# A change to a kernel

A Trainium2 kernel in raw Bass. Each change is traced through the code before it is run; then its result is given, and at the end why.

## The inputs

From the reference program:

~~~python
kernel_name = 'mk_hybrid_d1_jaxref_r4_156df9'
~~~

The reference program's inputs, by name, type and shape:

~~~text
L0_attn_a_x: float32 [2, 2048, 256]
L0_attn_a_Wq: float32 [16, 256, 16]
L0_attn_a_Wk: float32 [16, 256, 16]
L0_attn_a_Wv: float32 [16, 256, 16]
L0_attn_b_in_proj_w: float32 [8, 1024, 256]
L0_attn_b_conv_w: float32 [8, 512, 1, 4]
L0_attn_b_conv_b: float32 [8, 512]
L0_attn_b_out_proj_w: float32 [8, 256, 512]
L0_attn_b_router_w1: float32 [128, 256]
L0_attn_b_router_w2: float32 [8, 128]
L0_ffn_weight: float32 [256, 256]
~~~

## The kernel

This version passes the check below. Parts that the changes do not touch are left out, as marked.

~~~python
from contextlib import ExitStack
import numpy as np
import concourse.bass as bass
from concourse import mybir
F32 = mybir.dt.float32
F32R = mybir.dt.float32r
BF16 = mybir.dt.bfloat16
F16 = mybir.dt.float16
ALU = mybir.AluOpType
ACT = mybir.ActivationFunctionType
AX = mybir.AxisListType
P = 128
# ... lines 13 to 15 left out
SBLK = TOK // 512
# ... lines 17 to 63 left out
        self.normed, self.transposed, self.set = sem("norm_normed"), sem("norm_transposed"), sem("norm_set")
# ... lines 65 to 68 left out
class Norm:
# ... lines 70 to 123 left out
    def apply(self, eng, i, on_act=False):
        self.apply_ready(eng, i)
        for t in range(4):
            ins = self.apply_tile(eng, i, t, on_act)
        ins.then_inc(self.b.normed, 1)
# ... lines 129 to 187 left out
    by = env["raw_taps"][:, par] if job < X_JOBS else ones
# ... lines 189 to 195 left out
def phase_project(nc, env, consts, x, wq_t, wk_t, wv_t, wf_t, qk_parts):
    with ExitStack() as ctx:
# ... lines 198 to 218 left out
        norm = Norm(env, "pj", 0)
# ... lines 220 to 222 left out
        with nc.Block() as block:
# ... lines 224 to 250 left out
            def _(act):
                act.wait_ge(loaded_w, 48)
                act.activation(w_hi[:], w_raw[:], ACT.Copy).then_inc(w_hi_done, 1)
                norm.apply(act, 0, True)
                norm.high(act, 0)
                norm.apply(act, 1, True)
# ... lines 257 to 264 left out
                for i in range(SBLK):
# ... lines 266 to 274 left out
                    if i + 2 < SBLK:
                        norm.apply(act, i + 2, True)
# ... lines 277 to 368 left out
NORM_AHEAD = {66: [("moments", 0, 0), ("moments", 0, 1)], 67: [("moments", 0, 2), ("moments", 0, 3), ("root", 0, 0, 4)],
              68: [("moments", 0, 4), ("moments", 0, 5)], 69: [("moments", 0, 6), ("root", 0, 4, 3)],
              72: [("apply", 0, 0)], 74: [("apply", 0, 1)]}
# ... lines 372 to 381 left out
    out, pending, wait = [], None, 0
# ... lines 383 to 428 left out
        before = 2 if mine else 3
# ... lines 430 to 445 left out
def phase_attention(nc, env, qk_parts, max_rows, following, win_t, wout_t, taps_t):
    with ExitStack() as ctx:
# ... lines 448 to 498 left out
        with nc.Block() as block:
# ... lines 500 to 692 left out
            def _(dve):
# ... lines 694 to 697 left out
                    dve.tensor_reduce(mx[:, q % 2, qt, 2 * pair:2 * pair + 2, ch], ps_m[:, slot, :, 0:width],
                                      AX.X, ALU.max).then_inc(slot_read, 1)
                def negate(q, made):
                    dve.wait_ge(slot_read, made)
                    dve.tensor_reduce(nm[:], mx[:, q % 2, :, :, 0:q + 1], AX.X, ALU.max, negate=True)\
                       .then_inc(negated, 1)
                def fetch(slot, n, made):
                    dve.wait_ge(slot_made, made + 1)
                    dve.wait_ge(placed, n + 1)
                    dve.tensor_copy(lift_row[QK_ROWS:S_ROWS, :], slot_b[slot][QK_ROWS:S_ROWS, :]).then_inc(slot_read, 1)
                def place(b, q, made):
                    dve.wait_ge(slot_read, made)
                    dve.tensor_copy(qb[b][QK_ROWS:S_ROWS, :, q * 512:(q + 1) * 512],
                                    lift_row[QK_ROWS:S_ROWS, :].unsqueeze(1).to_broadcast([MAX_ROWS, GRP, 512]))\
                       .then_inc(placed, 1)
                dve.sem_inc(placed, 1)
                k = n = through = 0
                for step in first_prologue:
                    kind, b, q = step[:3]
                    if kind == "max":
                        max_step(step, k % 2, k)
                    elif kind == "negate":
                        negate(q, k)
                    elif kind == "lift":
                        fetch(k % 2, n, k)
                        n += 1
                        through = k + 1
                    elif kind == "place":
                        place(b, q, through)
                    k += kind in SLOT_KINDS
                def turn(g, order, n_pro=n_pro, pro_lifts=pro_lifts):
                    k = n_lift = n_turn = through = 0
                    for step in order:
                        kind, b, q = step[:3]
                        made = g * n_slot + n_pro + k
                        tile0 = b * KTILES + q * 4
                        if kind == "max":
                            max_step(step, k % 2, made)
                        elif kind == "moments":
                            dve.wait_ge(added, g * n_block + q + 1)
                            following.moments(dve, q)
                        elif kind == "apply":
                            following.apply(dve, q)
                        elif kind == "negate":
                            negate(q, made)
                        elif kind == "lift":
                            fetch(k % 2, g * n_block + pro_lifts + n_lift, made)
                            n_lift += 1
                            through = k + 1
                        elif kind == "place":
                            place(b, q, g * n_slot + n_pro + through)
                        elif kind == "turn":
                            dve.wait_ge(slot_made, made + 1)
                            link = Chain(dve, turn_chain, g * n_block + n_turn)
                            o = ps_m[:, k % 2, 0].rearrange("p (t h d) -> p t h d", t=4, h=GRP)
                            link(dve.reciprocal(rden[:], o[:, :, :, DH]))
                            dve.tensor_tensor(gain[:], o[:, :, :, 0:DH],
                                              rden[:].unsqueeze(3).to_broadcast([P, 4, GRP, DH]), ALU.mult)\
                               .then_inc(slot_read, 1)
                            through = k + 1
                            n_turn += 1
                        elif kind == "add":
                            dve.wait_ge(slot_read, g * n_slot + n_pro + through)
                            r = res[:, tile0:tile0 + 4, bass.ts(g, GRP * DH)]
                            dve.tensor_tensor(r, r, gain[:].rearrange("p t h d -> p t (h d)"), ALU.add).then_inc(added, 1)
                        k += kind in SLOT_KINDS
                turn(0, first_order, first_pro, first_lifts)
                for g in range(1, NGRP - 1):
                    turn(g, loop_order)
                turn(NGRP - 1, final_order)
def load_expert(sp, env, e, conv_b):
    par = e % 2
    buf, loaded = env["w_buf"], env["w_loaded"][par]
    n = W_COLS // W_PIECES
    for k in range(W_PIECES):
        sp.dma_start(buf[:, par, k * n:(k + 1) * n].bitcast(F32), env["wexp"][e, :, k * n:(k + 1) * n])\
          .then_inc(loaded, 16)
    sp.dma_start(env["b_buf"][:, par], conv_b[e:e + 1].to_broadcast([P, INNER])).then_inc(loaded, 16)
def fetch_rows(pool, env, b):
    got, rows_g = env["got"], env["rows_g"]
    pool.indirect_dma_start(got[:, b % 2], None, env["xn_d"],
                            bass.IndirectOffsetOnAxis(rows_g[:, b:b + 1], 0)).then_inc(env["fetched"][b % 2], 16)
ROWS = PICKS * TILES
CHUNK = 16
TOTALS = EXPERTS + SBLK
def phase_middle(nc, env, norm, w1_t, w2_t, upper, prefix, conv_b):
    with ExitStack() as ctx:
        def sb(n, shape, dt=F32):
            return ctx.enter_context(nc.sbuf_tensor("rt_" + n, shape, dt))
        def ps(n, shape):
            return ctx.enter_context(nc.psum_tensor("rt_" + n, shape, F32))
        def sem(n):
            return env["sem"]("rt_" + n)
        ident, ones, res = env["ident"], env["ones"], env["res"]
        w_tern, scale = env["w_tern"], env["scale"]
        w1_raw = sb("w1_raw", [P, KC, RH])
        w1_hi = sb("w1_hi", [P, KC, RH], F32R)
        w1_lo = sb("w1_lo", [P, KC, RH], F32R)
        w2 = sb("w2", [P, EXPERTS])
        above, ones_b = sb("above", [P, P], BF16), sb("ones_b", [P, P], BF16)
        tiles_before = sb("tiles_before", [P, 2, TILES * EXPERTS + TOTALS], BF16)
        counts = sb("counts", [P, 2, P], BF16)
        zrow = sb("zrow", [P, EMB])
        rh = sb("rh", [P, 2, 512])
        lg = sb("lg", [P, TILES, EXPERTS])
        ex = env["ex"]
        idx = sb("idx", [P, TILES, EXPERTS])
        cand = sb("cand", [P, TILES, EXPERTS])
        pick = sb("pick", [P, PICKS, TILES, EXPERTS], BF16)
        both = sb("both", [P, TILES, EXPERTS])
        wide2 = rh[:, 0].rearrange("p (k t e) -> p k t e", k=PICKS, e=EXPERTS)
        m0, m1, m2 = sb("m0", [P, TILES]), sb("m1", [P, TILES]), sb("m2", [P, TILES])
        few = sb("few", [P, 3, EXPERTS])
        few_i = sb("few_i", [P, 2, EXPERTS], mybir.dt.int32)
        later, fewer = sb("later", [P, EXPERTS, EXPERTS]), sb("fewer", [P, EXPERTS, EXPERTS])
        blocks, base, incl = few[:, 0], few[:, 1], few[:, 2]
        pos = sb("pos", [P, TILES, EXPERTS])
        at = sb("at", [P, ROWS])
        spent = cand[:].bitcast(mybir.dt.int32).rearrange("p t e -> p (t e)")
        at_i = spent[:, 0:2 * ROWS].rearrange("p (k n) -> p k n", k=2)
        tok_i = spent[:, 0:2 * BLK_COLS].rearrange("p (k n) -> p k n", k=2)
        slot, blk, token = sb("slot", [P, ROWS], F16), sb("blk", [P, ROWS], F16), sb("token", [P, ROWS], F16)
        cols = sb("cols", [P, P, CHUNK], F16)
        numbers = sb("numbers", [P, BLK_COLS])
        spare = sb("spare", [P, 1])
        on_slot = env["got"][:].bitcast(F16).rearrange("p a (n r) -> p a n r", r=CHUNK)
        on_blk = sb("on_blk", [P, 2, BLK_COLS, CHUNK], F16)
        listed = sb("listed", [P, 6, BLK_COLS])
        owner = sb("owner", [P, BLK_COLS, EXPERTS])
        own = sb("own", [P, BLK_COLS])
        own_i = sb("own_i", [P, BLK_COLS], mybir.dt.int32)
        rows_g, rows_w, rows_s = env["rows_g"], env["rows_w"], env["rows_s"]
        need, side, upto, final = env["need"], env["side"], env["upto"], env["final"]
        last_i = sb("last_i", [P, SBLK], mybir.dt.int32)
        loaded, w1_hi_done, w1_lo_done = sem("loaded"), sem("w1_hi"), sem("w1_lo")
        made, added, silu_done, logit = sem("made"), sem("added"), sem("silu"), sem("logit")
        norm.place(sb, ps, 2, made)
        ps_f = ps("ps_f", [P, 4, EMB])
        ps_r = ps("ps_r", [P, 512])
        ps_l = ps("ps_l", [P, TILES, EXPERTS])
        ps_c = norm.ps_t[:, 0, 0, 0:2 * P].rearrange("p (h n) -> p h n", h=2)
        ps_k, ps_n = norm.ps_t[:, 0, 1, 0:TILES * EXPERTS], norm.ps_t[:, 1, 0, 0:TOTALS]
        ps_s = ps_f[:, 2:4].rearrange("p a n -> p (a n)")
        shifted, exp_done = sem("shifted"), sem("exp")
        chain, idx_done, zeroed = sem("chain"), sem("idx"), sem("zeroed")
        xn_stored, res_stored, w_stored = [sem(f"xn_stored{j}") for j in range(XN_SLOTS)], env["res_stored"], env["w_stored"]
        picked, counted, counts_kept, ranked = sem("picked"), sem("counted"), sem("counts_kept"), sem("ranked")
        w_kept, chunks_made, summed, rows_listed = sem("w_kept"), sem("chunks_made"), sem("summed"), sem("rows_listed")
        chunks_used = sem("chunks_used")
        xn = env["norm"].xn
        with nc.Block() as block:
            @block.sync
            def _(sp):
                sp.dma_start(w1_raw[:], w1_t.rearrange("(c p) n -> p c n", p=P)).then_inc(loaded, 16)
                sp.dma_start(w2[:], w2_t).then_inc(loaded, 16)
                sp.dma_start(above[:], upper).then_inc(loaded, 16)
                sp.dma_start(tiles_before[:], prefix.rearrange("h p n -> p h n")).then_inc(loaded, 16)
                load_expert(sp, env, 0, conv_b)
                xn_d, res_d = env["xn_d"], env["res_d"]
                sp.wait_ge(zeroed, 1)
                for b in range(BATCH):
                    sp.dma_start(xn_d[b * (PAD + SEQ):b * (PAD + SEQ) + PAD, :], zrow[0:PAD, :]).then_inc(res_stored, 16)
                sp.dma_start(res_d[TOK:TOK + P, :], zrow[:]).then_inc(res_stored, 16)
                rv = res_d[0:TOK, :].rearrange("(n p) d -> p n d", p=P)
                for i in range(SBLK):
                    n = norm.base + SBLK + i
# ... lines 864 to 904 left out
            def _(act):
# ... lines 906 to 910 left out
                norm.apply(act, 2, True)
# ... lines 912 to 914 left out
                for n in range(2 * SBLK):
                    if n + 3 < 2 * SBLK:
# ... lines 917 to 919 left out
                        norm.apply(act, n + 3, True)
# ... lines 921 to 1088 left out
def phase_mixture(nc, env, norm, conv_b, out):
    with ExitStack() as ctx:
        def sb(n, shape, dt=F32):
            return ctx.enter_context(nc.sbuf_tensor("mx_" + n, shape, dt))
        def ps(n, shape):
            return ctx.enter_context(nc.psum_tensor("mx_" + n, shape, F32))
        def sem(n):
            return env["sem"]("mx_" + n)
        ident, w_buf, b_buf = env["ident"], env["w_buf"], env["b_buf"]
        rows_g, rows_w, rows_s = env["rows_g"], env["rows_w"], env["rows_s"]
        need, side, upto, final = env["need"], env["side"], env["upto"], env["final"]
        res_d, w_d = env["res_d"], env["w_d"].rearrange("r (p a) -> (r p) a", a=1)
        NG = 2
        got = [env["got"][:, j] for j in range(NG)]
        w_slot = [sb(f"w_slot{j}", [P, 1]) for j in range(4)]
        h_hi = sb("h_hi", [P, 2, TAPS * KC, P], F32R)
        h_lo = sb("h_lo", [P, 2, TAPS * KC, P], F32R)
        x_in = sb("x_in", [P, INNER])
        x_act, z_act = sb("x_act", [P, 2, INNER]), sb("z_act", [P, 2, INNER])
        a_hi = sb("a_hi", [P, CCH, P], F32R)
        a_lo = sb("a_lo", [P, CCH, P], F32R)
        y = [sb(f"y{j}", [P, EMB]) for j in range(2)]
        ps_xz, ps_ho = ps("ps_xz", [P, 2, 2, INNER]), ps("ps_ho", [P, 4, 512])
        ps_x, ps_z = ps_xz[:, 0], ps_xz[:, 1]
        ps_h = ps_ho[:, 0:2].rearrange("p a (n t) -> p (a n) t", t=P)
        ps_a = ps_ho[:, 2].rearrange("p (n t) -> p n t", t=P)
        ps_y = ps_ho[:, 3].rearrange("p (a n) -> p a n", a=2)
        res, w_tern, scale = env["res"], env["w_tern"], env["scale"]
        ps_f = ps_ho[:].rearrange("p (k a) (b n) -> p k (a b) n", k=2, b=2)
        made, added, stored = sem("made"), sem("added"), sem("stored")
        loaded = [sem(f"loaded{n}") for n in range(SBLK)]
        norm.place(sb, ps, 2, made, 1, ps_xz, [h[:].rearrange("p a (c t) n -> p a c (t n)", c=KC) for h in (h_hi, h_lo)])
        fetched = env["fetched"]
        w_got, w_ready, done = [sem(f"w_got{j}") for j in range(4)], sem("w_ready"), sem("done")
        turned, h_high, h_low = sem("turned"), sem("h_high"), sem("h_low")
        x_made, z_made, biased, x_silu, z_silu = sem("x_made"), sem("z_made"), sem("biased"), sem("x_silu"), sem("z_silu")
        gated, a_turned, a_high, a_low = sem("gated"), sem("a_turned"), sem("a_high"), sem("a_low")
        y_out, y_added = sem("y_out"), sem("y_added")
        with nc.Block() as block:
            @block.sync
            def _(sp):
                sp.sem_inc(done, 1)
                for e in range(EXPERTS):
                    if e > 1:
                        sp.wait_ge(done, sp.value_load(upto[0:1, e - 2:e - 1], min_val=1, max_val=NBLK + 1))
                        load_expert(sp, env, e, conv_b)
                    sp.wait_ge(env["w_loaded"][e % 2], (e // 2 + 1) * W_DMAS * 16)
                    sp.sem_inc(w_ready, 1)
                rv = res_d[0:TOK, :].rearrange("(n p) d -> p n d", p=P)
                for i in range(SBLK):
                    sp.wait_ge(y_added, sp.value_load(final[0:1, i:i + 1], min_val=16, max_val=NBLK * 16))
                    sp.dma_start(res[:, 4 * i:4 * i + 4, :], rv[:, 4 * i:4 * i + 4, :]).then_inc(loaded[i], 16)
                ov = out.rearrange("b (n p) d -> p (b n) d", p=P)
                for i in range(SBLK):
                    sp.wait_ge(added, i + 1)
                    sp.dma_start(ov[:, 4 * i:4 * i + 4, :], res[:, 4 * i:4 * i + 4, :]).then_inc(stored, 16)
                sp.wait_ge(stored, SBLK * 16)
            @block.gpsimd
            def _(pool):
                def fetch(b):
                    if b >= NG:
                        pool.wait_ge(turned, b - NG + 1)
                        fetch_rows(pool, env, b)
                    if b > 3:
                        pool.wait_ge(y_out, b - 3)
                    pool.indirect_dma_start(w_slot[b % 4][:], None, w_d,
                                            bass.IndirectOffsetOnAxis(rows_w[:, b:b + 1], 0)).then_inc(w_got[b % 4], 16)
                def spread(b):
                    pool.wait_ge(y_out, b + 1)
                    if b:
                        pool.wait_ge(y_added, b * 16)
                    pool.indirect_dma_start(res_d, bass.IndirectOffsetOnAxis(rows_s[:, b:b + 1], 0), y[b % 2][:], None,
                                            compute_op=ALU.add).then_inc(y_added, 16)
                pool.wait_ge(env["w_stored"], 16)
                for b in range(NG):
                    fetch(b)
                for b in range(NBLK):
                    if b + NG < NBLK:
                        fetch(b + NG)
                    if b > 1:
# ... lines 1169 to 1175 stand in the diff
            def _(pe):
                def turn(b):
                    pe.wait_ge(fetched[b % NG], (b // NG + 1) * 16)
                    if b:
                        pe.wait_ge(h_low, b)
                    for i in range(TAPS * KC):
                        ins = pe.transpose(ps_h[:, i], got[b % NG][:, i * P:(i + 1) * P], ident[:])
                    ins.then_inc(turned, 1)
                def product(out, h, w, col, first, last):
                    hi, lo = (w[:, bass.ds(k, PIECE)] for k in (col, col + PIECE))
                    for k, (a, z) in enumerate(((h_hi, hi), (h_hi, lo), (h_lo, hi))):
                        ins = pe.matmul(out, a[:, h[0], h[1]], z, start=first and k == 0, stop=last and k == 2)
                    return ins
                def gate_in(b, base):
                    pe.wait_ge(h_low, b + 1)
                    if b > 1:
                        pe.wait_ge(z_silu, b - 1)
                    for kc in range(KC):
                        ins = product(ps_z[:, b % 2], (b % 2, (TAPS - 1) * KC + kc), w_flat,
                                      base + (X_JOBS + kc) * 2 * PIECE, kc == 0, kc == KC - 1)
                    ins.then_inc(z_made, 1)
                def conv_in(b, base, part):
                    if b > 1 and part == 0:
                        pe.wait_ge(biased, b - 1)
                    for j in range(part * X_JOBS // 2, (part + 1) * X_JOBS // 2):
                        ins = product(ps_x[:, b % 2], (b % 2, j), w_flat, base + j * 2 * PIECE, j == 0, j == X_JOBS - 1)
                    if part == 1:
                        ins.then_inc(x_made, 1)
                def act_turn(b):
                    pe.wait_ge(gated, b + 1)
                    if b:
                        pe.wait_ge(a_low, b)
                    for c in range(CCH):
                        ins = pe.transpose(ps_a[:, c], x_act[:, b % 2, c * P:(c + 1) * P], ident[:])
                    ins.then_inc(a_turned, 1)
                def project_out(b, base):
                    pe.wait_ge(a_low, b + 1)
                    if b > 1:
                        pe.wait_ge(y_out, b - 1)
                    for c in range(CCH):
                        at = base + (X_JOBS + KC + c // 2) * 2 * PIECE + (c % 2) * EMB
                        hi, lo = (w_flat[:, bass.ds(k, EMB)] for k in (at, at + PIECE))
                        for k, (a, w) in enumerate(((a_hi, hi), (a_hi, lo), (a_lo, hi))):
                            ins = pe.matmul(ps_y[:, b % 2], a[:, c], w, start=(c == 0 and k == 0),
                                            stop=(c == CCH - 1 and k == 2))
                    ins.then_inc(done, 1)
                w_flat = w_buf[:].rearrange("p a n -> p (a n)")
                turn(0)
                base = None
                for b in range(NBLK + 1):
                    before, live = base, b < NBLK
                    if live:
                        ready = pe.value_load(need[0:1, b:b + 1], min_val=1, max_val=EXPERTS)
                        base = pe.value_load(side[0:1, b:b + 1], min_val=0, max_val=1) * W_COLS
                        pe.wait_ge(w_ready, ready)
                        gate_in(b, base)
                        conv_in(b, base, 0)
                    if b:
                        act_turn(b - 1)
                    if b + 1 < NBLK:
                        turn(b + 1)
                    if live:
                        conv_in(b, base, 1)
                    if b:
                        project_out(b - 1, before)
                pe.wait_ge(biased, NBLK)
                norm.turn(pe, 0)
                pe.wait_ge(z_silu, NBLK)
                pe.wait_ge(h_low, NBLK)
                for i in range(SBLK):
                    norm.wait_parts(pe, i)
                    if i == 1:
                        pe.wait_ge(a_low, NBLK)
                        pe.wait_ge(y_out, NBLK)
                    if i > 1:
                        pe.wait_ge(added, i - 1)
                    hi, lo = norm.xt_hi[:, i % 2], norm.xt_lo[:, i % 2]
                    for t in range(4):
                        parts = [(a, c) for c in range(KC) for a in (hi, lo)]
                        for k, (a, c) in enumerate(parts):
                            ins = pe.matmul(ps_f[:, i % 2, t], a[:, c, t * P:(t + 1) * P], w_tern[:, c],
                                            start=(k == 0), stop=(k == 2 * KC - 1))
                    ins.then_inc(made, 1)
                    for n in ((1, 2) if i == 0 else (i + 2,)):
                        if n < SBLK:
                            norm.turn(pe, n)
            @block.scalar
            def _(act):
                def high(b):
                    act.wait_ge(turned, b + 1)
                    if b > 1:
                        act.wait_ge(x_made, b - 1)
                    act.activation(h_hi[:, b % 2], ps_h, ACT.Copy).then_inc(h_high, 1)
                def evacuate(b):
                    act.wait_ge(done, b + 2)
                    act.wait_ge(w_got[b % 4], (b // 4 + 1) * 16)
                    if b > 1:
                        act.wait_ge(y_added, (b - 1) * 16)
                    act.activation(y[b % 2][:], ps_y[:, b % 2], ACT.Copy, scale=w_slot[b % 4][:, 0:1]).then_inc(y_out, 1)
                high(0)
                for b in range(NBLK + 2):
                    if 0 < b <= NBLK:
                        act.wait_ge(biased, b)
                        if b > 2:
                            act.wait_ge(a_turned, b - 2)
                        act.activation(x_act[:, (b - 1) % 2], x_in[:], ACT.Silu).then_inc(x_silu, 1)
                    if b > 1:
                        evacuate(b - 2)
                    if b < NBLK:
                        act.wait_ge(z_made, b + 1)
                        if b > 1:
                            act.wait_ge(gated, b - 1)
                        act.activation(z_act[:, b % 2], ps_z[:, b % 2], ACT.Silu).then_inc(z_silu, 1)
                    if 0 < b <= NBLK:
                        act.wait_ge(a_turned, b)
                        if b > 1:
                            act.wait_ge(done, b)
                        act.activation(a_hi[:], ps_a, ACT.Copy).then_inc(a_high, 1)
                    if b + 1 < NBLK:
                        high(b + 1)
# ... lines 1296 to 1306 stand in the diff
                    dve.wait_ge(h_high, b + 1)
                    if b > 1:
                        dve.wait_ge(x_made, b - 1)
                    dve.tensor_tensor(h_lo[:, b % 2], ps_h, h_hi[:, b % 2].bitcast(F32), ALU.subtract).then_inc(h_low, 1)
                low(0)
                for b in range(NBLK + 1):
                    if b:
                        base = dve.value_load(side[0:1, b - 1:b], min_val=0, max_val=1)
                        dve.wait_ge(x_made, b)
                        if b > 1:
                            dve.wait_ge(x_silu, b - 1)
                        bias = b_buf[:, bass.ds(base, 1), :].rearrange("p a n -> p (a n)")
                        dve.tensor_tensor(x_in[:], ps_x[:, (b - 1) % 2], bias, ALU.add).then_inc(biased, 1)
                        dve.wait_ge(x_silu, b)
                        dve.wait_ge(z_silu, b)
                        dve.tensor_tensor(x_act[:, (b - 1) % 2], x_act[:, (b - 1) % 2], z_act[:, (b - 1) % 2], ALU.mult)\
                           .then_inc(gated, 1)
                    if b:
                        dve.wait_ge(a_high, b)
                        if b > 1:
                            dve.wait_ge(done, b)
                        dve.tensor_tensor(a_lo[:], ps_a, a_hi[:].bitcast(F32), ALU.subtract).then_inc(a_low, 1)
                    if b + 1 < NBLK:
                        low(b + 1)
                for i in range(SBLK):
                    dve.wait_ge(loaded[i], 16)
                    norm.moments(dve, i)
                norm.low(dve, 0)
                for i in range(SBLK):
                    if i + 1 < SBLK:
                        norm.low(dve, i + 1)
                    dve.wait_ge(made, i + 1)
                    r = res[:, 4 * i:4 * i + 4, :]
                    dve.scalar_tensor_tensor(out=r, in0=ps_f[:, i % 2], scalar=scale[:, 0:1], in1=r,
                                             op0=ALU.mult, op1=ALU.add).then_inc(added, 1)
def transformer(nc, x, wq_t, wk_t, wv_t, win_t, taps_t, conv_b, wout_t, w1_t, w2_t, wf_t,
                identity, identity_b, mask_q, mask_k, max_rows, ones, upper, prefix, out):
    qk_parts = nc.dram_tensor("qk_parts", [2, 3, EMB, TOK], BF16, kind="Internal").ap()
    with ExitStack() as ctx:
        def keep(name, shape, dt=F32):
            return ctx.enter_context(nc.sbuf_tensor("sb_" + name, shape, dt))
        env = {"sem": lambda name: ctx.enter_context(nc.semaphore(name))}
        env["wexp"] = nc.dram_tensor("wexp", [EXPERTS, P, W_COLS], F32, kind="Internal").ap()
        env["xn_d"] = nc.dram_tensor("xn_d", [BATCH * (PAD + SEQ), EMB], F32, kind="Internal").ap()
        env["res_d"] = nc.dram_tensor("res_d", [TOK + P, EMB], F32, kind="Internal").ap()
        env["w_d"] = nc.dram_tensor("w_d", [P, TILES * EXPERTS], F32, kind="Internal").ap()
        consts = {"ident": (identity, F32, P), "ones": (ones, F32, P), "identb": (identity_b, BF16, P),
                  "mask_q": (mask_q, BF16, P), "mask_k": (mask_k, BF16, P)}
        for name, (_, dt, n) in consts.items():
            env[name] = keep(name, [P, n], dt)
        env["res"] = keep("res", [P, TILES, EMB])
        env["const_loaded"], env["const_dmas"] = env["sem"]("const_loaded"), len(consts)
        env["w_tern"], env["scale"] = keep("w_tern", [P, KC, EMB], F32R), keep("scale", [P, 1])
        env["norm"] = NormBuffers(env, keep)
        norm_mid, norm_last = Norm(env, "mid", SBLK), Norm(env, "last", 3 * SBLK)
        with ExitStack() as attention:
            def for_attention(name, shape, dt=F32):
                return attention.enter_context(nc.sbuf_tensor(name, shape, dt))
            env["v_all"] = for_attention("v_all", [P, TILES, HEADS, DH])
            for name in ("k", "q"):
                env[name] = [for_attention(f"at_{name}0", [S_ROWS, GRP, SEQ], BF16)]
            env["qk_loaded"] = [env["sem"](f"qk_loaded{b}") for b in range(BATCH)]
            env["stored"] = [env["sem"](f"qk_stored{j}") for j in range(2)]
            phase_project(nc, env, consts, x, wq_t, wk_t, wv_t, wf_t, qk_parts)
            env["raw"], env["raw_taps"] = (for_attention(n, [P, 2, PIECE]) for n in ("ex_raw", "ex_taps"))
            env["piece"] = for_attention("ex_piece", [P, PIECE])
            env["expanded"] = for_attention("ex_out", [P, 2, 2 * PIECE], F32R)
            for name in ("piece_loaded", "piece_stored"):
                env[name] = [env["sem"](f"{name}{j}") for j in range(2)]
            for name in ("piece_made", "piece_done"):
                env[name] = env["sem"](name)
            phase_attention(nc, env, qk_parts, max_rows, norm_mid, win_t, wout_t, taps_t)
        with ExitStack() as mixture:
            def for_mixture(name, shape, dt=F32):
                return mixture.enter_context(nc.sbuf_tensor(name, shape, dt))
            env["w_buf"] = for_mixture("w_buf", [P, 2, W_COLS], F32R)
            env["b_buf"] = for_mixture("b_buf", [P, 2, INNER])
            env["got"] = for_mixture("got", [P, 2, TAPS * EMB])
            env["ex"] = for_mixture("ex", [P, TILES, EXPERTS])
            env["fetched"] = [env["sem"](f"fetched{j}") for j in range(2)]
            for name in ("rows_g", "rows_w", "rows_s"):
                env[name] = for_mixture(name, [P, BLK_COLS], mybir.dt.uint32)
            for name, n in (("need", BLK_COLS), ("side", BLK_COLS), ("upto", EXPERTS), ("final", SBLK)):
                env[name] = for_mixture(name, [P, n], mybir.dt.int32)
            env["w_loaded"] = [env["sem"](f"w_loaded{j}") for j in range(2)]
            env["res_stored"], env["w_stored"] = env["sem"]("res_stored"), env["sem"]("w_stored")
            phase_middle(nc, env, norm_mid, w1_t, w2_t, upper, prefix, conv_b)
            phase_mixture(nc, env, norm_last, conv_b, out)
def kernel(L0_attn_a_x, L0_attn_a_Wq, L0_attn_a_Wk, L0_attn_a_Wv, L0_attn_b_in_proj_w, L0_attn_b_conv_w,
           L0_attn_b_conv_b, L0_attn_b_out_proj_w, L0_attn_b_router_w1, L0_attn_b_router_w2, L0_ffn_weight):
    import ml_dtypes
    import concourse.bacc as bacc
    from concourse.bass_utils import run_bass_kernel_spmd
    def heads_out(w):
        return np.ascontiguousarray(np.asarray(w).transpose(1, 0, 2).reshape(EMB, HEADS * DH))
    def t(w):
        return np.ascontiguousarray(np.swapaxes(np.asarray(w), -1, -2))
    bf16 = ml_dtypes.bfloat16
    above = np.triu(np.ones((P, P), np.float32), 1)
    before_tiles = np.zeros((TILES, EXPERTS, TILES * EXPERTS + TOTALS), np.float32)
    for tile in range(TILES):
        for e in range(EXPERTS):
            before_tiles[tile, e, (tile + 1) * EXPERTS + e:TILES * EXPERTS:EXPERTS] = 1.0
            before_tiles[tile, e, TILES * EXPERTS + e] = 1.0
        before_tiles[tile, EXPERTS - 1, TILES * EXPERTS + EXPERTS + tile // 4:] = 1.0
    before_tiles = before_tiles.reshape(2, P, TILES * EXPERTS + TOTALS)
    rows = np.zeros((3, GRP, GRP, SEQ), np.float32)
    for h in range(GRP):
        rows[:, h, h] = 1.0
    arrays = {
        "x": np.asarray(L0_attn_a_x), "wq_t": heads_out(L0_attn_a_Wq), "wk_t": heads_out(L0_attn_a_Wk),
        "wv_t": heads_out(L0_attn_a_Wv), "win_t": t(L0_attn_b_in_proj_w),
# ... lines 1419 to 1430 left out
~~~

## The check

Each version is built for the chip and then run in the instruction-level simulator with its race detector on. The run must end, and the outputs must be finite and agree with the reference within bounds. A version can fail by a data race, a semaphore race, a deadlock, NaN or inf, wrong values, a read of memory that it has not written, or a refusal by the build. The simulator fills memory that was never written with NaN and refuses most reads of bytes that still belong to an earlier tile. The race detector takes semaphore waits and drains, with what follows from them, as order. Queue order serves between TensorE's matmuls and transposes, except in the row-tile case below; on another engine it does not order a compute instruction's write after an earlier compute instruction's read, whatever the distance. It also counts as data races, when nothing orders them, two engines on one PSUM bank and 32-partition quadrant, reads included; two matmuls from different row tiles of one tiling mode into one bank and quadrant; and two Pool instructions in which different Q7 cores both read or both write the same 16 partitions, the cores being counted from each operand's start partition. A wait on an engine's compute instruction covers its earlier compute instructions. Most reads of SBUF or PSUM bytes last written under another tensor's name are refused, padding included.

## Change 1, to the kernel above

~~~diff
--- before.py
+++ after.py
@@ -1169,7 +1169,7 @@
                         spread(b - 2)
                 for b in range(NBLK - 2, NBLK):
                     spread(b)
-                for i, n in ((0, 1), (1, 1), (2, 2), (4, 2), (6, 2)):
+                for i, n in ((0, 1), (1, 2), (3, 2), (5, 3)):
                     norm.root_of(pool, i, n)
                 pool.wait_ge(y_added, NBLK * 16)
             @block.tensor
@@ -1296,11 +1296,10 @@
                 norm.apply(act, 0, True)
                 norm.high(act, 0)
                 norm.apply(act, 1, True)
-                norm.apply(act, 2, True)
                 for i in range(1, SBLK):
                     norm.high(act, i)
-                    if i + 2 < SBLK:
-                        norm.apply(act, i + 2, True)
+                    if i + 1 < SBLK:
+                        norm.apply(act, i + 1, True)
             @block.vector
             def _(dve):
                 def low(b):
~~~

### Trace

1. Inventory. Hunk 1, Pool in `phase_mixture`: root groups change from (0,1),(1,1),(2,2),(4,2),(6,2) to (0,1),(1,2),(3,2),(5,3). They touch the norm statistics and whatever semaphore `root_of` raises. Hunk 2, ACT: `norm.apply(act, 2, True)` before the loop goes, and the in-loop apply moves from `i + 2` to `i + 1`. It touches `xn` slots, `normed`, and their order against `high`.

2. Coverage of roots. Old: 0; 1; 2,3; 4,5; 6,7. New: 0; 1,2; 3,4; 5,6,7. Both give blocks 0 to 7 once each, so SBLK = 8 agrees with both lists.

3. Coverage of applies. Before the loop: 0 and 1. i=1 gives 2, i=4 gives 5, i=6 gives 7, and i=7 gives none because 8 < 8 is false. Each block is applied once in ascending order, so `normed` gets eight increments as before. High: 0, then 1 to 7, once each.

4. Does a wider or odd-start group overrun scratch or wrap a ring? The body of `root_of` is left out. Printed evidence: `NORM_AHEAD` issues `("root", 0, 0, 4)` and `("root", 0, 4, 3)`, so widths 4 and 3 are already used. It also has moments 0 to 6 made before `("apply", 0, 0)` at step 72, so at least seven blocks of statistics are live together. A ring of two or four blocks is therefore excluded, and start 5 with width 3 ends at block 7, where old (6,2) ended too.

5. Can the count `apply_ready` waits for be wrong under new groups? Its body is left out. The same class serves groups 4 and 3 in the middle phase and 1,1,2,2,2 here, so a count fixed to one grouping would not serve both. Whether it counts blocks or looks up recorded groups, the Pool closure stands before the ACT closure. Nothing printed shows a hard-wired table.

6. Can a wider root wait on something that waits on an apply? Root (1,2) needs moments 1 and 2; root (5,3) needs 5, 6, 7. DVE runs `dve.wait_ge(loaded[i], 16)` then `norm.moments(dve, i)` for all eight blocks before `norm.low(dve, 0)`. `loaded[i]` comes from SP after `y_added` reaches `final`, raised by the Pool scatters. All `spread(b)` calls stand before the roots in Pool's queue. SP's loads come before its `added` waits. No edge returns from an apply to moments.

7. ACT against PE, first trips. ACT: apply 0, high 0, apply 1, high 1, apply 2, high 2. PE: turn 0, product 0, turn 1, turn 2, product 1, turn 3. Turn 0 needs apply 0. Product 0 needs high 0 and low 0. Turn 1 needs apply 1, which ACT issues after high 0 only. High 1 needs turn 1, already ahead of turn 2 in PE's queue. Apply 2 follows, then turn 2 can run. No cycle.

8. Middle and last trips. i=4: high 4 needs turn 4, placed after product 2; then apply 5 serves turn 5, placed after product 3. Product 3 needs high 3, earlier on ACT, and low 3. i=6: high 6, apply 7; turn 7 stands after product 5, then high 7. PE waits `added >= i - 1` for i > 1: product 5 needs added 4, and DVE reaches that with low 4, made 4, all earlier. DVE's low 1 before made 1 needs turn 1, after product 0 which needs no DVE work past low 0. Chain closes.

9. Does high 1 lose an order that apply 2 gave? Removed from in front of it are apply 2's waits on roots and a free `xn` slot. High 1 writes the second half of `xt_hi`, which aliases `h_hi`. Its source is turn 1, on PE after every mixture matmul and after `pe.wait_ge(z_silu, NBLK)` and `pe.wait_ge(h_low, NBLK)`. TensorE matmuls complete in program order per the Trainium skill's page "TensorE: Matmul & The Clock Gate", so that data is free by then. ACT and DVE share no new PSUM pairing; the `high` and `low` bodies are untouched.

10. `xn` slot reuse. Apply i now issues after high i-1, hence after transpose i-1 completed. Every older slot has then been read by PE, so reuse is safer than before with any ring of two or more slots. PE's reader of block i waits for `normed` in `turn`, whose count order is unchanged.

11. Operands, dtypes and space are unchanged; root width 3 was used by the same code. Weighing: the riskiest access is root (5,3) and its readers, closed by `("root", 0, 4, 3)` together with seven live blocks. The ordering only narrows ACT's lead, with no cycle. The remaining doubt lies in left-out bodies of `root_of` and `apply_ready`. The forecast is a pass.

Verdict before the run: it passes the check (chance of passing: 88 in 100).

### Result

The version passed the check.

## Why change 1 passed

A near version failed with a semaphore race:

~~~text
SemaphoreRace: PE (I-35372) waits for semaphore $104 norm_normed >= 27, which can be met by Activation (I-36708) (incremented it to 27) and also by DVE (I-38719) (incremented it to 28): on hardware the wait may pass after either.
~~~

From that version to this one:

~~~diff
--- before.py
+++ after.py
@@ -779,5 +779,4 @@
                             bass.IndirectOffsetOnAxis(rows_g[:, b:b + 1], 0)).then_inc(env["fetched"][b % 2], 16)
 ROWS = PICKS * TILES
-LAST_ON_DVE = (3, 6)
 CHUNK = 16
 TOTALS = EXPERTS + SBLK
@@ -1300,5 +1299,5 @@
                 for i in range(1, SBLK):
                     norm.high(act, i)
-                    if i + 1 < SBLK and i + 1 not in LAST_ON_DVE:
+                    if i + 1 < SBLK:
                         norm.apply(act, i + 1, True)
             @block.vector
@@ -1334,6 +1333,4 @@
                 norm.low(dve, 0)
                 for i in range(SBLK):
-                    if i + 2 in LAST_ON_DVE:
-                        norm.apply(dve, i + 2)
                     if i + 1 < SBLK:
                         norm.low(dve, i + 1)
~~~

`norm_normed` is where reordering the applies could most easily break. `apply` ends in `ins.then_inc(self.b.normed, 1)`, and PE waits for a running count.

With base `3 * SBLK` = 24, blocks 0, 1 and 2 bring it to 25, 26 and 27. In the near version `LAST_ON_DVE = (3, 6)` moved blocks 3 and 6 to DVE with `norm.apply(dve, i + 2)`. PE's wait for 27 means block 2, from Activation. DVE's block 3 increment was ordered neither after that wait nor after Activation's increment to 27. If it landed first it could supply 27 while block 2 was unfinished. The message names this: Activation to 27, DVE to 28.

Here every mixture apply is on ACT, through `norm.apply(act, 0, True)`, `norm.apply(act, 1, True)` and `norm.apply(act, i + 1, True)`. Blocks 0 to 7 come once each in ascending order, and ScalarE's queue is strict FIFO, so 27 can only mean block 2. The deciding rule is in the message: a wait must not be meetable by either of two unordered increments.

The middle norm also mixes engines: DVE is given applies 0 and 1 in attention, ACT starts at 2 in the next phase. The separate blocks likely order those.

The waits close too, as far as the printed lines show: high 1 reads the result of turn 1, which PE issues before turn 2, so ACT can reach apply 2 and meet turn 2's wait.

On a chip. No chip run of this version is shown, and a pass in the simulator leaves that open.

The trace in hindsight. The forecast was right. Step 3 decided it, counting eight ascending increments, though it never said that one engine makes them all, which is the property the near version lost. Steps 7 and 8 close the deadlock question; their turn, product and `added` counts recount correctly. One label in step 5 is false: "groups 4 and 3 in the middle phase". Those roots stand in `NORM_AHEAD` beside attention's steps; they serve `norm_mid`, but ahead of the middle phase. Steps 4 and 5 rested on the left-out bodies of `root_of` and `apply_ready`, step 9 on those of `place` and `high`, and step 10 on `turn`. The pass settles for the simulator that groups (1,2), (3,2) and (5,3) are accepted.

To carry over. When a change moves or reorders producers that raise one counting semaphore, list for each waited value which engine's increment supplies it, and check that no unordered increment from another engine can supply it instead.
